# A change to a kernel

A Trainium2 kernel in raw Bass. Each change is traced through the code before it is run; then its result is given, and at the end why.

## The inputs

From the reference program:

~~~python
kernel_name = 'mk_gnn_resnorm_d2_gnn_r8_e57a64'
~~~

The reference program's inputs, by name, type and shape:

~~~text
x: float32 [12500, 64]
src: int32 [400000]
dst: int32 [400000]
L0_gnn_W1: float32 [128, 64]
L0_gnn_b1: float32 [64]
L0_gnn_W2: float32 [64, 64]
L0_gnn_b2: float32 [64]
L1_gnn_W: float32 [64, 256]
L1_gnn_att_src: float32 [1, 4, 64]
L1_gnn_att_dst: float32 [1, 4, 64]
L1_gnn_bias: float32 [64]
~~~

## The kernel

This version passes the check below. Parts that the changes do not touch are left out, as marked.

~~~python
import concourse.bass as bass
from concourse import mybir
from contextlib import ExitStack
N, E, D, H = 12500, 400000, 64, 4
P = 128
NB = -(-N // P)
LAST = N - (NB - 1) * P
TG = 8
GE = TG * P
GS = 8
TS = TG * GS
NT = E // P
NG = -(-E // GE)
NS = -(-NG // GS)
G = NS * GS
T = G * TG
EP = T * P
XW = D + 1 + H
UW = H * (D + 1)
YW = UW + H + 1
BIG = 2.0 ** 100
STEPS = G + NB - 1
AHEAD = 2 * GS - 1
PAST = AHEAD + 1
BF = 3 * D
PADNODE = 1000000
NC = -(-NT // P)
RL = NT - (NC - 1) * P
NU = -(-NC // 4)
NCH = 7
BC = NB // NCH
PAIRS = NB // 2
LENT = (TS - 1, 0)
LOAD = 8
FOURS = -(-NB // 4)
XCUT = [0, 32, 64, NB]
QCUT = [0, 32, 64, 80, NB]
EPS = 1e-5
def build(nc, x, src, dst, W1, b1, W2, b2, W, att_src, att_dst, bias, out, q_dram, x_dram, srcT_dram,
          dstT_dram, flag_dram):
    f32, i32, bf16 = mybir.dt.float32, mybir.dt.int32, mybir.dt.bfloat16
    ALU, ACT, AX = mybir.AluOpType, mybir.ActivationFunctionType, mybir.AxisListType
    ds = bass.ds
    ctx = ExitStack()
    with ctx:
        def sb(name, shape, dt=f32):
            return ctx.enter_context(nc.sbuf_tensor(name, shape, dt))
        def sem(name):
            return ctx.enter_context(nc.semaphore(name))
        state = sb("state", [P, NB * UW])
        big = sb("big", [P, 2 * TS * XW + NB * XW])
        x1 = big[:, 2 * TS * XW:].rearrange("p (b d) -> p b d", d=XW)
        Mx = x1[:, :, D + 1:XW]
        S = sb("S", [P, 5 * TG, P], bf16)
        ST = sb("ST", [P, TG, P], bf16)
        Y = sb("Y", [P, TG, YW])
        rowD = sb("rowD", [P, GE], i32)
        rowX = sb("rowX", [P, GE + 1])
        rowR = rowX[0:32, :]
        rowA = sb("rowA", [P, GE])
        rowF = rowA[0:32, :]
        idx = sb("idx", [P, 2, TS], i32)
        dstc = sb("dstc", [P, 2, TS])
        edgeM = sb("edgeM", [P, 2 * TS, H])
        edgeE = sb("edgeE", [P, 2 * TS, H + 1])
        edgeA = sb("edgeA", [P, TG, 32])
        ident = sb("ident", [P, P])
        identb = sb("identb", [P, P], bf16)
        iotaf = rowX[:, 0:P]
        blk = sb("blk", [P, NB])
        Bt = sb("Bt", [1, AHEAD + G + 2], i32)
        adst = sb("adst", [P, NB, H])
        adp = sb("adp", [P, NB, 3, H], bf16)
        adx = sb("adx", [P, TG, H])
        zz = sb("zz", [P, 2, TG, H])
        lz = sb("lz", [P, 2, TG, H])
        dw = sb("dw", [P, TG, H])
        few = sb("few", [P, 8 * H + 2 + TG // 2])
        nz = few[:, 0:3 * H].rearrange("p (a h) -> p a h", h=H)
        mnew = few[:, 3 * H:4 * H]
        dd = few[:, 4 * H:6 * H].rearrange("p (a h) -> p a h", h=H)
        ee = few[:, 6 * H:8 * H].rearrange("p (a h) -> p a h", h=H)
        warm = few[:, 8 * H:8 * H + 2]
        rel = few[:, 8 * H + 2:8 * H + 2 + TG // 2].bitcast(bf16)
        Tm = sb("Tm", [P, H, D + 1])
        usum = Tm[:, 0, 0:D]
        wsb = rowA[:, 0:H * D]
        attb = rowA[:, H * D:3 * H * D].rearrange("p (a c) -> p a c", a=2)
        w1 = rowA[0:D + 1, 3 * H * D:3 * H * D + 2 * D]
        va2 = rowA[:, 3 * H * D + 2 * D:3 * H * D + 2 * D + 4 * H]
        mv = edgeA[:, :, :].rearrange("p j c -> p (j c)")
        mean, var = mv[:, 0:NB], mv[:, NB:2 * NB]
        max_flat = edgeM[:, :, :].rearrange("p t h -> p (t h)")
        edge_flat = edgeE[:, :, :].rearrange("p t h -> p (t h)")
        b2q = max_flat[0:3, 2 * P:2 * P + TG * D // 2].bitcast(bf16)
        wf = max_flat[:, 0:2 * D].rearrange("p (a d) -> p a d", a=2)
        biasb = edge_flat[:, 400:400 + D]
        w2d = edge_flat[:, 2 * D + 2:4 * D + 2]
        onesb = edge_flat[0:3, 4 * D + 2:4 * D + 2 + P // 2].bitcast(bf16)
        Yf = Y[:, :, :].rearrange("p t d -> p (t d)")
        b2r = Yf[0:1, 0:2 * TG * D].rearrange("p (a c) -> p a c", a=2)
        b2p = Yf[0:1, 2 * TG * D:2 * TG * D + 3 * TG * D // 2].bitcast(bf16).rearrange("p (k c) -> p k c", k=3)
        pu = ctx.enter_context(nc.psum_tensor("pu", [P, 2 * 512], f32))
        ps = [ctx.enter_context(nc.psum_tensor(f"ps{i}", [P, 512], f32)) for i in range(6)]
        ps += [pu[:, 0:512], pu[:, 512:1024]]
        iotas = [ps[3][:, 0:P], ps[5][:, 0:P]]
        wb = ps[1][:, 0:TG * H].rearrange("p (t h) -> p t h", h=H)
        x0 = state[:, 0:NB * D].rearrange("p (b d) -> p b d", d=D)
        pq = state[:, NB * D:4 * NB * D].bitcast(bf16).rearrange("p (x b k d) -> p x b k d", x=2, k=3, d=D)
        acc = state[:, :].rearrange("p (b h d) -> p b h d", h=H, d=D + 1)
        g0 = big[:, 0:TS * BF].bitcast(bf16).rearrange("p (t k d) -> p t k d", k=3, d=D)
        g0r = big[:, 0:TS * BF].bitcast(bf16).rearrange("p (t d) -> p t d", d=BF)
        g1 = big[:, 0:2 * TS * XW].rearrange("p (t d) -> p t d", d=XW)
        h1 = Yf[:, 0:TG * D].rearrange("p (t d) -> p t d", d=D)
        az1 = Yf[:, TG * D:2 * TG * D].rearrange("p (t d) -> p t d", d=D)
        az2 = Yf[:, 2 * TG * D:3 * TG * D]
        h2 = ps[1][:, :]
        h2p = rowX[:, 0:3 * TG * D // 2].bitcast(bf16).rearrange("p (k c) -> p k c", k=3)
        h1T = rowA[:, 0:4 * P].rearrange("p (t e) -> p t e", e=P)
        Sf = S[:, 3 * TG:5 * TG, :].rearrange("p t n -> p (t n)").bitcast(f32).rearrange("p (t n) -> p t n", n=P)
        FLAGS = E // P
        edges = big[:, 2 * TS * (BF // 2):2 * TS * (BF // 2) + FLAGS + 1]
        rows_i = big[:, 0:NC * P].bitcast(i32)
        rows_f = big[:, NC * P:2 * NC * P]
        srcT = big[:, 2 * NC * P:2 * NC * P + T].bitcast(i32)
        dstT = big[:, 2 * NC * P + T:2 * NC * P + 2 * T]
# ... lines 127 to 144 left out
        LAGS = [{"rel": 0, "S": 0, "stp": 0, "sts": 0, "z0": 0, "z1": 0, "az0": 0,
                 "az1": 0, "h0": 1, "h1": 1, "htp": 1, "hts": 1, "z2": 1, "az2": 1,
                 "h2": 2, "hi": 2, "rest": 2, "mid": 2, "lo": 3, "U": 3, "us": 4, "acc": 4},
                {"rel": 0, "S": 0, "stp": 0, "sts": 1, "ad": 1, "adx": 2, "zz": 2,
                 "lz": 2, "dw": 2, "w": 2, "sf0": 2, "sf1": 3, "y0": 3, "y1": 3, "U0": 3, "U1": 3, "nz": 4,
                 "nl": 4, "np": 4, "mnew": 4, "dd": 4, "e": 4, "mb": 4, "tm": 4, "old": 5, "acc": 5}]
        L = [{n: sem(f"l{l}_{n}") for n in LAGS[l]} for l in range(2)]
        class Turn:
            def __init__(self, eng, l, sn, r=0, b=0, tail=-1):
                self.eng, self.l, self.sn, self.r, self.b, self.tail = eng, l, sn, r, b, tail
                self.values = {}
            def has(self, lag):
                return lag > self.tail
            def after(self, stage, back):
                if back not in self.values:
                    value = self.sn + (PAST + 1 - back)
                    self.values[back] = value if isinstance(value, int) else self.eng.snap(value)
                self.eng.wait_ge(L[self.l][stage], self.values[back])
        class Past:
            def __init__(self, eng, name, n, top):
                self.eng, self.top = eng, top
                self.regs = [eng.alloc_register(f"{name}{j}") for j in range(n)]
                for x in self.regs:
                    eng.reg_mov(x, 0)
            def back(self, n):
                return self.eng.snap(self.regs[n - 1], min_val=0, max_val=self.top)
            def push(self, value):
                for a, b in zip(self.regs[::-1], self.regs[-2::-1]):
                    self.eng.reg_mov(a, b)
                self.eng.reg_mov(self.regs[0], value)
        def tails(eng, l, turn):
            for k in range(max(LAGS[l].values())):
                turn(Turn(eng, l, STEPS + k, tail=k))
        def prime(eng, l, names):
            for n in names.split():
                eng.sem_inc(L[l][n], PAST - LAGS[l][n])
# ... lines 181 to 196 left out
        def supers(eng, body):
            with eng.Fori(0, NS // 2) as q:
                body(q * 2, q, 0)
                body(q * 2 + 1, q, 1)
            if NS % 2:
                body(NS - 1, NS // 2, 0)
        def apart(eng):
            eng.sem_inc(idle, 1)
        class Walk:
            def __init__(self, eng, name):
                self.eng = eng
                self.first, self.last, self.ahead = [eng.alloc_register(f"{name}_{x}") for x in ("first", "last", "ahead")]
                eng.reg_mov(self.first, 0)
                eng.reg_mov(self.last, self.block(AHEAD + 1))
                eng.reg_mov(self.ahead, 0)
            def block(self, at):
                return self.eng.value_load(Bt[0:1, ds(at, 1)], min_val=0, max_val=NB - 1)
# ... lines 214 to 227 left out
            def steps(self, l, i, turn, arrive=None, between=None):
                apart(self.eng)
                with self.eng.Fori(0, GS if between is None else GS - 1) as r:
                    self.group(l, i, r, turn, arrive)
                if between is not None:
                    between()
                    apart(self.eng)
                    self.group(l, i, GS - 1, turn, arrive)
        @block.sync
        def _(sp):
# ... lines 238 to 249 left out
            for h in range(2):
                sp.dma_start(wsb[h * D:(h + 1) * D, :], W[:, :]).then_inc(s["load"], 16)
            sp.dma_start(biasb[:, :], bias.rearrange("(a d) -> a d", a=1).to_broadcast([P, D])).then_inc(s["load"], 16)
            sp.dma_start(attb[:, 0, :], att_src.rearrange("a h d -> a (h d)").to_broadcast([P, H * D])
                         ).then_inc(s["load"], 16)
            sp.dma_start(attb[:, 1, :], att_dst.rearrange("a h d -> a (h d)").to_broadcast([P, H * D])
                         ).then_inc(s["load"], 16)
            def q_chunk(k):
                sp.wait_ge(tab0["v"], -(-QCUT[k + 1] // 4))
                sp.dma_start(q_dram.rearrange("(b p) d -> p b d", p=P)[:, QCUT[k]:QCUT[k + 1], :],
                             pq[:, 1, QCUT[k]:QCUT[k + 1], :, :].rearrange("p b k d -> p b (k d)")
                             ).then_inc(s["q_out"], 16)
# ... lines 262 to 280 left out
            def chunk(l, i, half):
                sp.wait_ge(gdone, i + (l * NS + 1))
                sp.dma_start(idx[:, half, :], srcT_dram[:, ds(i * TS, TS)]).then_inc(idx_in[half], 16)
                sp.wait_ge(fredge_flatd, i + (l * NS + 1))
                sp.dma_start(dstc[:, half, :], dstT_dram[:, ds(i * TS, TS)]).then_inc(dst_in[half], 16)
            numbers = [rowD[32:33, k * P:(k + 1) * P] for k in range(2)]
            picked = [sp.alloc_register(f"row{j}") for j in range(LOAD)]
            def row_numbers(l, i, half):
                sp.dma_start(numbers[half], src[ds(i * GE * GS + LENT[l] * P, P)].rearrange("(a e) -> a e", a=1)
                             ).then_inc(row_no[half], 16)
            def buffer_free(l, i):
                r = LENT[l] // TG
                gone = sp.value_load(Bt[0:1, ds(i * GS + r, 1)], min_val=0, max_val=NB - 1)
                sp.wait_ge(L[l]["y1" if l else "z1"], sp.snap(i * GS + gone + (r + PAST - AHEAD)))
            def fetch_rows(l, half, lo, hi):
                for a in range(lo, hi, LOAD):
                    sp.reg_load(picked, numbers[half][:, a:a + LOAD])
                    for j in range(LOAD):
                        row = sp.snap(picked[j], min_val=0, max_val=N - 1)
                        o = (g1 if l else g0r)[a + j:a + j + 1, half * TS + LENT[l], :]
                        sp.dma_start(o, (x_dram if l else q_dram)[ds(row, 1), :]).then_inc(rows_here[l][half][j % 2], 16)
            ROWCUT = [min(P, LOAD * -(-P * r // (LOAD * (GS - 1)))) for r in range(GS)]
# ... lines 303 to 390 left out
                    def steps_before(r):
                        gone = pool.value_load(Bt[0:1, ds(i * GS + r, 1)], min_val=0, max_val=NB - 1)
                        return pool.snap(i * GS + gone + (r + PAST - AHEAD))
# ... lines 394 to 410 left out
        def _(dve):
            v = nc.vector
            count = [0]
            def link(ins):
                count[0] += 1
                ins.then_inc(vch, 1)
                dve.wait_ge(vch, count[0])
# ... lines 418 to 438 left out
            def rows(k):
                dve.wait_ge(s["rows_in"], 32 * (k + 1))
                if k:
                    dve.wait_ge(s["rt"], NU)
                link(v.tensor_copy(rows_f[:, 0:(NC - 1) * P], rows_i[:, 0:(NC - 1) * P]))
                v.tensor_copy(rows_f[0:RL, (NC - 1) * P:NC * P],
                              rows_i[0:RL, (NC - 1) * P:NC * P]).then_inc(s["rf"], 1)
# ... lines 446 to 459 left out
            def four(ap, n):
                return ap[:, 0:n * P].rearrange("p (b x d) -> p x b d", x=2, d=D)
# ... lines 462 to 480 left out
            def hv(ap, h):
                return ap[:, h * 4:(h + 1) * 4, :]
            def places(k, half):
                k.after("S", 1)
                v.tensor_scalar(rel[:, :], dstc[:, half, ds(k.r * TG, TG)], blk[:, ds(k.b, 1)], None,
                                ALU.subtract).then_inc(L[k.l]["rel"], 1)
            def onehot(k, buf):
                k.after("rel", 0)
                v.tensor_tensor(S[:, ds(buf, TG), :], iotas[k.l][:, :].unsqueeze(1).to_broadcast([P, TG, P]),
                                rel[:, :].unsqueeze(2).to_broadcast([P, TG, P]),
                                ALU.is_equal).then_inc(L[k.l]["S"], 1)
            blocks = Past(dve, "block", 4, NB - 1)
            def turn0(half):
                m = L[0]
                def turn(k):
                    if k.has(4):
                        k.after("U", 4)
                        k.after("acc", 5)
                        v.tensor_reduce(usum[:, :], ps[6][:, 0:BF].rearrange("p (k d) -> p d k", k=3),
                                        AX.X, ALU.add).then_inc(m["us"], 1)
                    if k.has(3):
                        k.after("mid", 3)
                        v.tensor_tensor(h2p[:, 2, :], h2, h2p[:, 1, :], ALU.subtract).then_inc(m["lo"], 1)
                    if k.has(0):
                        places(k, half)
                        onehot(k, (k.sn % 4) * TG)
                        k.peek()
                    elif k.has(3):
                        k.after("lo", 3)
                    if k.has(4):
                        b = blocks.back(4 - max(k.tail, 0))
                        k.after("us", 4)
                        v.tensor_tensor(x0[:, ds(b, 1), :], x0[:, ds(b, 1), :], usum[:, :].unsqueeze(1),
                                        ALU.add).then_inc(m["acc"], 1)
                    if k.has(1):
                        for h in range(2):
                            k.after(f"az{h}", 1)
                            v.tensor_tensor(hv(h1, h), ps[4 + h][:, 0:256].rearrange("p (t d) -> p t d", d=D),
                                            hv(az1, h), ALU.max).then_inc(m[f"h{h}"], 1)
                    if k.has(2):
                        k.after("az2", 2)
                        k.after("lo", 3)
                        v.tensor_tensor(h2, ps[7][:, :], az2, ALU.max).then_inc(m["h2"], 1)
                        k.after("hi", 2)
                        v.tensor_tensor(h2, h2, h2p[:, 0, :], ALU.subtract).then_inc(m["rest"], 1)
                    if k.has(0):
                        blocks.push(k.b)
                return turn
            walk0 = Walk(dve, "walk0")
            def steps0(i, q, half):
                dve.wait_ge(dst_in[half], (q + 1) * 16)
                walk0.steps(0, i, turn0(half))
                dve.sem_inc(fredge_flatd, 1)
# ... lines 534 to 546 left out
            link(v.tensor_tensor(edges[:, 0:FLAGS], whole[:, 1:FLAGS + 1], whole[:, 0:FLAGS], ALU.not_equal))
            v.tensor_scalar(edges[:, 0:FLAGS], edges[:, 0:FLAGS], -BIG, None, ALU.mult).then_inc(s["flag"], 1)
            supers(dve, steps0)
            tails(dve, 0, turn0(0))
            dve.wait_ge(L[0]["acc"], STEPS + PAST)
            prime(dve, 1, "y1")
            dve.wait_ge(s["flag_out"], 32)
            link(v.memset(x1[:, :, D:D + 1], 1.0))
            def chunk_of(ap, c):
                return ap[:, c * BC:(c + 1) * BC]
            def centre(y, c, base):
                mm = mean[:, c * BC:(c + 1) * BC]
                link(v.tensor_reduce(mm, y, AX.X, ALU.add))
                link(v.tensor_scalar(mm, mm, 1.0 / D, None, ALU.mult))
                v.tensor_tensor(y, y, mm.unsqueeze(2).to_broadcast([P, BC, D]), ALU.subtract).then_inc(centred, 1)
            def spreads(c, base):
                vv = var[:, c * BC:(c + 1) * BC]
                dve.wait_ge(squared, base + c + 1)
                link(v.tensor_reduce(vv, ln_t[c % 2], AX.X, ALU.add))
                v.tensor_scalar(vv, vv, 1.0 / D, EPS, ALU.mult, ALU.add).then_inc(spread, 1)
            def scale(y, c, base):
                vv = var[:, c * BC:(c + 1) * BC]
                dve.wait_ge(rooted, base + c + 1)
                link(v.reciprocal(vv, vv))
                v.tensor_tensor(y, y, vv.unsqueeze(2).to_broadcast([P, BC, D]), ALU.mult).then_inc(normed, 1)
            def logits(c):
                dve.wait_ge(tab1["m"], c + 1)
                po = ps[6 + c % 2][:, 0:BC * 2 * H].rearrange("p (b e) -> p b e", e=2 * H)
                v.tensor_copy(adst[:, c * BC:(c + 1) * BC, :], po[:, :, H:2 * H])
                v.tensor_copy(x1[:, c * BC:(c + 1) * BC, D + 1:XW], po[:, :, 0:H]).then_inc(tab1["v"], 1)
            centre(chunk_of(x0, 0), 0, 0)
            for c in range(NCH):
# ... lines 579 to 581 left out
                if c:
                    logits(c - 1)
                scale(chunk_of(x0, c), c, 0)
            logits(NCH - 1)
            dve.wait_ge(tab1["v"], NCH)
# ... lines 587 to 592 left out
            for h in range(H):
                link(v.tensor_copy(acc[:, :, h, :], x1[:, :, 0:D + 1]))
            dve.wait_ge(x_out, 16 * NCH)
            link(v.tensor_tensor(Mx[:, :, :], Mx[:, :, :], adst[:, :, :], ALU.add))
            link(v.scalar_tensor_tensor(Mx[:, :, :], Mx[:, :, :], 0.2, Mx[:, :, :], ALU.mult, ALU.max))
            link(v.tensor_tensor(x1[:, :, 0:D], x1[:, :, 0:D], biasb.unsqueeze(1).to_broadcast([P, NB, D]), ALU.add))
            link(v.memset(S[:, :, :], 0.0))
            link(v.tensor_copy(iotas[1][:, :], iotas[0][:, :]))
            link(v.memset(rowR[:, 0:1], -BIG))
            link(v.memset(rowR[:, GE:GE + 1], -BIG))
            link(v.memset(ps[0][:, :], 0.0))
            link(v.memset(ps[2][:, :], 0.0))
            link(v.memset(ps[6][:, :], 0.0))
            link(v.memset(ps[7][:, :], 0.0))
            link(v.memset(Y[:, :, :], 0.0))
            link(v.memset(mnew[:, :], 0.0))
            link(v.memset(warm[:, :], 0.0))
            link(v.memset(wb[:, :, :], 0.0))
            link(v.memset(Tm[:, :, :], 0.0))
            link(v.memset(ee[:, :, :], 1.0))
            dve.sem_inc(sgv, 1)
            prime(dve, 1, "rel S adx zz lz dw y0 nz nl np mnew dd old acc")
            dve.sem_inc(clean, 1)
            def arrived(i, q, half):
                dve.wait_ge(gath[half], q * (16 * (TS - 1)) + 16 * (TS - 1))
                for a in range(2):
                    dve.wait_ge(rows_here[1][half][a], q * (8 * P) + 8 * P)
                dve.sem_inc(gdone, 1)
                gt = g1[:, half * TS:(half + 1) * TS, D + 1:XW].rearrange("p (g j) h -> p j h g", j=TG)
                v.tensor_copy(edgeA[:, :, :].rearrange("p j (h g) -> p j h g", h=H), gt).then_inc(sgv, 1)
                dve.wait_ge(row_in, i * (16 * H) + 16 * H)
                v.tensor_scalar(rowF[0:GS, :], rowR[0:GS, 1:GE + 1], -1.0, None, ALU.is_lt).then_inc(sgv, 1)
            def maxima(i, half):
                def lk(n, ins):
                    ins.then_inc(dvs, 1)
                    dve.wait_ge(dvs, i * 4 + n)
                dve.wait_ge(sgp, i * 2 + 1)
                pf = [ps[3][0:32, :], ps[4][0:32, :]]
                for h in range(2):
                    lk(1 + h, v.tensor_tensor_scan(pf[h], rowR[:, h * 512:h * 512 + 512], pf[h],
                                                   -BIG if h == 0 else pf[0][:, 511:512], ALU.add, ALU.max))
                rowM = rowD[0:32, :].bitcast(f32)
                for h in (1, 0):
                    a = v.tensor_tensor_scan(rowM[:, h * 512:h * 512 + 512][:, ::-1],
                                             rowR[:, h * 512 + 1:h * 512 + 513][:, ::-1], pf[h][:, ::-1],
                                             -BIG if h == 1 else rowM[:, 512:513], ALU.add, ALU.max)
                    a.then_inc(sgv, 1)
                    if h:
# ... lines 641 to 645 left out
                v.tensor_copy(edgeM[:, own, :].rearrange("p (g j) h -> p j h g", j=TG), pm).then_inc(dvs, 1)
                v.tensor_scalar(edgeE[:, own, H].rearrange("p (g j) -> p j g", j=TG), fl, BIG, None, ALU.mult)
                dve.wait_ge(dvs, i * 4 + 3)
                lk(4, v.tensor_tensor(edgeE[:, own, 0:H].rearrange("p (g j) h -> p j h g", j=TG),
                                      edgeM[:, own, :].rearrange("p (g j) h -> p j h g", j=TG), fl.unsqueeze(2).to_broadcast([P, TG, H, GS]), ALU.mult))
                dve.sem_inc(sgv, 1)
            tiles = Past(dve, "tile", 3, 2 * TS - TG)
            blocks1 = Past(dve, "blk", 5, NB - 1)
            def weigh(k, h, at):
                k.after(f"U{h}", 4)
                rows = slice(h * 4, h * 4 + 4)
                v.tensor_tensor(Y[:, rows, 0:UW].rearrange("p t (h d) -> p t h d", h=H),
                                g1[:, ds(at + h * 4, 4), 0:D + 1].unsqueeze(2).to_broadcast([P, 4, H, D + 1]),
                                wb[:, rows, :].unsqueeze(3).to_broadcast([P, 4, H, D + 1]),
                                ALU.mult).then_inc(L[1][f"y{h}"], 1)
            def turn1(half):
                m = L[1]
                def turn(k):
                    t = max(k.tail, 0)
                    if k.has(3):
                        at = tiles.back(3 - t)
                        k.after("w", 3)
                        weigh(k, 0, at)
                    if k.has(0):
                        k.peek()
                    if k.has(5):
                        ab = acc[:, ds(blocks1.back(5 - t), 1), :, :].rearrange("p b h d -> p (b h) d")
                        k.after("e", 5)
                        v.tensor_tensor(ab, ab, ee[:, 0, :].unsqueeze(2).to_broadcast([P, H, D + 1]), ALU.mult
                                        ).then_inc(m["old"], 1)
                    if k.has(3):
                        weigh(k, 1, at)
                    if k.has(5):
                        k.after("old", 5)
                        k.after("tm", 5)
                        v.tensor_tensor(ab, ab, Tm[:, :, :], ALU.add).then_inc(m["acc"], 1)
                    if k.has(2):
                        here = tiles.back(2 - t)
                        zf = zz[:, :, :, :].rearrange("p a t h -> p (a t h)")
                        k.after("ad", 2)
                        v.tensor_reduce(adx[:, :, :],
                                        ps[2][:, 0:TG * 3 * H].rearrange("p (t k h) -> p t h k", k=3, h=H),
                                        AX.X, ALU.add).then_inc(m["adx"], 1)
                    if k.has(4):
                        b = blocks1.back(4 - t)
                        mb = Mx[:, ds(b, 1), :]
                        ends = pu[:, ds((k.sn % 2) * 512, YW)]
                        k.after("U1", 4)
                        v.tensor_tensor(nz[:, 0:1, :], ends[:, UW:UW + H].unsqueeze(1), adst[:, ds(b, 1), :],
                                        ALU.add).then_inc(m["nz"], 1)
                    if k.has(2):
                        k.after("adx", 2)
                        v.tensor_tensor(zz[:, 0], g1[:, ds(here, TG), D + 1:XW], adx[:, :, :], ALU.add)
                        v.tensor_tensor(zz[:, 1], edgeM[:, ds(here, TG), :], adx[:, :, :], ALU.add
                                        ).then_inc(m["zz"], 1)
                    if k.has(4):
                        k.after("nz", 4)
                        v.scalar_tensor_tensor(nz[:, 1, :], nz[:, 0, :], 0.2, nz[:, 0, :], ALU.mult, ALU.max
                                               ).then_inc(m["nl"], 1)
                    if k.has(2):
                        k.after("zz", 2)
                        v.scalar_tensor_tensor(lz[:, :, :, :].rearrange("p a t h -> p (a t h)"), zf, 0.2, zf,
                                               ALU.mult, ALU.max).then_inc(m["lz"], 1)
                    if k.has(4):
                        k.after("nl", 4)
                        v.scalar_tensor_tensor(nz[:, 2, :], ends[:, UW + H:YW].to_broadcast([P, H]), -BIG,
                                               nz[:, 1, :], ALU.add, ALU.add).then_inc(m["np"], 1)
                    if k.has(2):
                        k.after("lz", 2)
                        v.tensor_tensor(dw[:, :, :], lz[:, 0], lz[:, 1], ALU.subtract).then_inc(m["dw"], 1)
                    if k.has(4):
                        k.after("np", 4)
                        v.tensor_tensor(mnew[:, :].unsqueeze(1), nz[:, 2:3, :], mb, ALU.max
                                        ).then_inc(m["mnew"], 1)
                    if k.has(0):
                        places(k, half)
                    if k.has(4):
                        k.after("mnew", 4)
                        v.tensor_tensor(dd[:, 0:1, :], mb, mnew[:, :].unsqueeze(1), ALU.subtract)
                        v.tensor_tensor(dd[:, 1, :], nz[:, 2, :], mnew[:, :], ALU.subtract).then_inc(m["dd"], 1)
                    if k.has(0):
                        k.after("sf1", 3)
                        onehot(k, (k.sn % 3) * TG)
                        tiles.push(k.r * TG + half * TS)
                        blocks1.push(k.b)
                return turn
            walk1 = Walk(dve, "walk1")
            def steps1(i, q, half):
                maxima(i, half)
                dve.wait_ge(dst_in[half], (q + 1 + (NS - NS // 2 if half == 0 else NS // 2)) * 16)
                last = isinstance(i, int) and i == NS - 1
                walk1.steps(1, i, turn1(half), between=None if last else lambda: arrived(i + 1, q + half, 1 - half))
                dve.sem_inc(fredge_flatd, 1)
            arrived(0, 0, 0)
            supers(dve, steps1)
            tails(dve, 1, turn1(0))
            dve.wait_ge(L[1]["acc"], STEPS + PAST)
            link(v.tensor_scalar(Mx[:, :, :], acc[:, :, :, D], 1e-16, None, ALU.add))
            link(v.reciprocal(Mx[:, :, :], Mx[:, :, :]))
            link(v.tensor_scalar(Mx[:, :, :], Mx[:, :, :], 1.0 / H, None, ALU.mult))
            def heads(j):
                if j >= 4:
                    dve.wait_ge(fin["tp"], j - 3)
                v.tensor_tensor(o2[j % 4].rearrange("p (b h d) -> p b h d", b=2, h=H), acc[:, j * 2:j * 2 + 2, :, 0:D],
                                Mx[:, j * 2:j * 2 + 2, :].unsqueeze(3).to_broadcast([P, 2, H, D]), ALU.mult
                                ).then_inc(fin["st"], 1)
            def residual(g):
                n = min(8, NB - g * 8)
                dve.wait_ge(fin["m"], g * 4 + n // 2)
                v.tensor_tensor(x1[:, g * 8:g * 8 + n, 0:D], x1[:, g * 8:g * 8 + n, 0:D],
                                ps[6 + g % 2][:, 0:n * D].rearrange("p (b d) -> p b d", d=D), ALU.add
                                ).then_inc(fin["v"], 1)
# ... lines 758 to 773 left out
        def _(pe):
            t_ = nc.tensor
            pe.wait_ge(s["idn"], 2)
            def index_rows(k, q):
                pe.wait_ge(s["rf"], k + 1)
                u = k * NU + q
                if u >= 2:
                    pe.wait_ge(s["rc"], u - 1)
                for c in range(q * 4, min(q * 4 + 4, NC)):
                    n = P if c < NC - 1 else RL
                    last = t_.transpose(ps[u % 2][:, c % 4 * P:c % 4 * P + n], rows_f[0:n, c * P:c * P + P],
                                        ident[0:n, 0:n])
                last.then_inc(s["rt"], 1)
# ... lines 787 to 811 left out
            def transposes(k, buf):
                k.after("S", 0)
                k.after("sts", 1)
                hot = S[:, ds(buf, TG), :]
                o = ps[0][:, :].bitcast(bf16)
                for t in range(TG):
                    last = t_.transpose(o[:, t * P:t * P + P], hot[:, t, :], identb[:, :])
                last.then_inc(L[k.l]["stp"], 1)
            def turn0(half):
                m = L[0]
                def turn(k):
                    if k.has(3):
                        buf = ((k.sn + 1) % 4) * TG
                        hot = S[:, ds(buf, TG), :]
                        k.after("lo", 3)
                        k.after("us", 4)
                        for t in range(TG):
                            last = t_.matmul(ps[6][:, 0:BF].rearrange("p (k d) -> p k d", k=3), hot[:, t, :],
                                             h2p[:, :, t * D:t * D + D], start=(t == 0), stop=(t == TG - 1))
                        last.then_inc(m["U"], 1)
                    if k.has(0):
                        transposes(k, (k.sn % 4) * TG)
                    if k.has(1):
                        k.after("hts", 2)
                        for h in range(2):
                            k.after(f"h{h}", 1)
                            for j in range(2):
                                last = t_.transpose(ps[2][:, (h * 2 + j) * P:(h * 2 + j) * P + P],
                                                    h1[:, h * 4 + 2 * j:h * 4 + 2 * j + 2, :]
                                                    .rearrange("p t d -> p (t d)"), ident[:, :])
                        last.then_inc(m["htp"], 1)
                    if k.has(0):
                        k.after("sts", 0)
                        for h in range(2):
                            for j in range(3):
                                t_.matmul(ps[4 + h][:, 0:256], identb[:, :],
                                          g0[:, ds(k.r * TG + (half * TS + 4 * h), 4), j, :], start=(j == 0),
                                          stop=False, skip_group_check=True)
                            for t in range(4):
                                for j in range(3):
                                    last = t_.matmul(ps[4 + h][:, t * D:t * D + D], ST[:, h * 4 + t, :],
                                                     pq[:, 0, ds(k.b, 1), j, :], start=False,
                                                     stop=(t == 3 and j == 2), skip_group_check=True)
                            last.then_inc(m[f"z{h}"], 1)
                        k.peek()
                    if k.has(1):
                        k.after("h2", 2)
                        t_.matmul(ps[7][:, :], onesb[:, :], b2q[:, :], start=True, stop=False,
                                  skip_group_check=True)
                        k.after("hts", 1)
                        for j in range(4):
                            last = t_.matmul(ps[7][:, j * P:j * P + P], h1T[:, j, :], w2d[:, :], start=False,
                                             stop=(j == 3), skip_group_check=True)
                        last.then_inc(m["z2"], 1)
                return turn
            walk0 = Walk(pe, "pe_walk0")
            def steps0(i, q, half):
                walk0.steps(0, i, turn0(half), lambda g: pe.wait_ge(ready, g + 1))
# ... lines 870 to 894 left out
            def turn_logits(i):
                pe.wait_ge(sgv, i * 5 + 2)
                apart(pe)
                for j in range(TG):
                    last = t_.transpose(ps[3 + j // 4][0:32, (j % 4) * P:(j % 4) * P + P], edgeA[:, j, :], ident[:, :])
                last.then_inc(sgp, 1)
# ... lines 901 to 906 left out
                                 rowF[0:GS, j * P:(j + 1) * P], ident[0:GS, 0:GS])
                for h in (1, 0):
                    if h == 0:
                        pe.wait_ge(sgv, i * 5 + 5)
                        apart(pe)
                    for j in range(h * 4, h * 4 + 4):
                        last = t_.transpose(ps[4][:, j * 32:j * 32 + 32], rowM[:, j * P:(j + 1) * P], ident[0:32, 0:32])
                last.then_inc(sgp, 1)
            pe_blocks = Past(pe, "pe_block", 1, NB - 1)
            def sums(k, h):
                k.after(f"sf{h}", 3)
                k.after(f"y{h}", 3)
                bank = pu[:, ds(((k.sn + 1) % 2) * 512, YW)]
                for t in range(h * 4, h * 4 + 4):
                    last = t_.matmul(bank, Sf[:, t, :], Y[:, t, :], start=(t == 0), stop=(t == 7))
                last.then_inc(L[1][f"U{h}"], 1)
            def turn(k):
                if k.has(3):
                    k.after("tm", 5)
                    sums(k, 0)
                if k.has(1):
                    dests = adp[:, ds(pe_blocks.back(1 - max(k.tail, 0)), 1), :, :].rearrange("p b k h -> p (b k h)")
                    k.after("adx", 2)
                    k.after("sts", 1)
                    for t in range(TG):
                        last = t_.matmul(ps[2][:, t * 3 * H:(t + 1) * 3 * H], ST[:, t, :], dests,
                                         start=True, stop=True)
                    last.then_inc(L[1]["ad"], 1)
                if k.has(3):
                    sums(k, 1)
                if k.has(0):
                    k.after("S", 0)
                    k.after("sts", 1)
                    o = ps[0][:, :].bitcast(bf16)
                    hot = S[:, ds((k.sn % 3) * TG, TG), :]
                    for t in range(TG):
                        last = t_.transpose(o[:, t * P:t * P + P], hot[:, t, :], identb[:, :])
                    last.then_inc(L[1]["stp"], 1)
                    pe_blocks.push(k.b)
                    k.peek()
            walk1 = Walk(pe, "pe_walk1")
            def steps1(i, q, half):
                turn_maxima(i)
                walk1.steps(1, i, turn, between=None if isinstance(i, int) and i == NS - 1 else lambda: turn_logits(i + 1))
# ... lines 951 to 975 left out
        def _(act):
            a_ = nc.scalar
            with nc.allow_non_contiguous_dma(reason="one destination per group"):
                act.dma_start(Bt[0:1, AHEAD:AHEAD + NG], dst.rearrange("(g e) -> g e", e=64)[0::GE // 64, 0:1]
                              .rearrange("g e -> e g")).then_inc(s["b_ld"], 16)
            def rows(k):
                a = (src, dst)[k]
                if k:
                    act.wait_ge(s["rf"], 1)
                act.dma_start(rows_i[:, 0:(NC - 1) * P].rearrange("p (c e) -> p c e", e=P),
                              a[0:(NC - 1) * P * P].rearrange("(c p e) -> p c e", p=P, e=P)
                              ).then_inc(s["rows_in"], 16)
                act.dma_start(rows_i[0:RL, (NC - 1) * P:NC * P],
                              a[(NC - 1) * P * P:E].rearrange("(p e) -> p e", e=P)).then_inc(s["rows_in"], 16)
            def index_rows(k, q):
                act.wait_ge(s["rt"], k * NU + q + 1)
                n = min(4 * P, NT - q * 4 * P)
                a_.copy((srcT, dstT)[k][:, q * 4 * P:q * 4 * P + n], ps[(k * NU + q) % 2][:, 0:n]
                        ).then_inc(s["rc"], 1)
            def four(ap, n):
                return ap[:, 0:n * P].rearrange("p (b x d) -> p x b d", x=2, d=D)
            for k in range(FOURS + 2):
                if k < FOURS:
                    n = min(4, NB - k * 4)
                    act.wait_ge(tab0["tp"], k + 1)
                    if k >= 2:
                        act.wait_ge(tab0["m"], k - 1)
                    a_.copy(stT[k % 2][0:D, 0:n * P], ps[4 + k % 2 * 2][0:D, 0:n * P]).then_inc(tab0["tc"], 1)
                if 1 <= k <= FOURS:
                    a = k - 1
                    n = min(4, NB - a * 4)
                    act.wait_ge(tab0["m"], a + 1)
                    a_.copy(pq[:, :, a * 4:a * 4 + n, 0, :], four(ps[5 + a % 2 * 2], n)).then_inc(tab0["p0"], 1)
                if k >= 2:
                    a = k - 2
                    n = min(4, NB - a * 4)
                    act.wait_ge(tab0["r"], a + 1)
                    a_.copy(pq[:, :, a * 4:a * 4 + n, 1, :], four(res[a % 2], n)).then_inc(tab0["p1"], 1)
                if k == 2:
                    rows(0)
# ... lines 1016 to 1022 left out
            def to_sbuf(k):
                k.after("stp", 0)
                a_.copy(ST[:, :, :], ps[0][:, :].bitcast(bf16).rearrange("p (t n) -> p t n", t=TG)
                        ).then_inc(L[k.l]["sts"], 1)
            def turn0(k):
# ... lines 1028 to 1030 left out
                if k.has(2):
                    k.after("U", 3)
                    k.after("h2", 2)
                    a_.copy(h2p[:, 0, :], h2).then_inc(m["hi"], 1)
                if k.has(1):
                    k.after("htp", 1)
                    a_.copy(h1T[:, :, :], ps[2][:, :].rearrange("p (t n) -> p t n", t=4)).then_inc(m["hts"], 1)
                if k.has(2):
                    k.after("rest", 2)
                    a_.copy(h2p[:, 1, :], h2).then_inc(m["mid"], 1)
                if k.has(0):
                    for h in range(2):
                        k.after(f"z{h}", 0)
                        a_.mul(az1[:, h * 4:h * 4 + 4, :],
                               ps[4 + h][:, 0:256].rearrange("p (t d) -> p t d", d=D), 0.01
                               ).then_inc(m[f"az{h}"], 1)
                        k.peek()
                if k.has(1):
                    k.after("z2", 1)
                    a_.mul(az2, ps[7][:, :], 0.01).then_inc(m["az2"], 1)
            walk0 = Walk(act, "act_walk0")
            def steps0(i, q, half):
                walk0.steps(0, i, turn0)
# ... lines 1054 to 1057 left out
            def square(y, c, base):
                act.wait_ge(centred, base + c + 1)
                if c >= 2:
                    act.wait_ge(spread, base + c - 1)
                a_.activation(ln_t[c % 2], y, ACT.Square).then_inc(squared, 1)
            def root(c, base):
                vv = var[:, c * BC:(c + 1) * BC]
                act.wait_ge(spread, base + c + 1)
                a_.activation(vv, vv, ACT.Sqrt).then_inc(rooted, 1)
            square(x0[:, 0:BC, :], 0, 0)
            for c in range(NCH):
# ... lines 1069 to 1071 left out
                act.wait_ge(normed, c + 1)
                a_.copy(x1[:, c * BC:(c + 1) * BC, 0:D], x0[:, c * BC:(c + 1) * BC, :]).then_inc(x1_ok, 1)
                for h, us in enumerate((range(0, 4), range(4, BC // 2))):
                    act.wait_ge(tab1["tp"], c * 2 + 1 + h)
                    if c >= 2:
                        act.wait_ge(tab1["m"], c - 1)
                    a_.copy(xT[c % 2][:, us[0] * P:(us[-1] + 1) * P], ps[4 + h][:, 0:len(us) * P]
                            ).then_inc(tab1["tc"], 1)
            act_tiles = Past(act, "act_tile", 3, 2 * TS - TG)
            act_blocks = Past(act, "act_block", 4, NB - 1)
            def ends(k, h, back):
                k.after(f"U{h}", back + 1)
                at = act_tiles.back(back - max(k.tail, 0))
                a_.copy(Y[:, h * 4:h * 4 + 4, UW:YW], edgeE[:, ds(at + h * 4, 4), :])
                a_.copy(Sf[:, h * 4:h * 4 + 4, :], S[:, ds(((k.sn + (3 - back)) % 3) * TG + 4 * h, 4), :]
                        ).then_inc(L[1][f"sf{h}"], 1)
            def turn1(half):
                m = L[1]
                def turn(k):
                    if k.has(1):
                        k.after("stp", 1)
                        a_.copy(ST[:, :, :], ps[0][:, :].bitcast(bf16).rearrange("p (t n) -> p t n", t=TG)
                                ).then_inc(m["sts"], 1)
                    if k.has(0):
                        k.peek()
                    if k.has(3):
                        ends(k, 1, 3)
                    if k.has(2):
                        k.after("dw", 2)
                        k.after("y1", 3)
                        a_.activation(wb[:, :, :], dw[:, :, :], ACT.Exp).then_inc(m["w"], 1)
                    if k.has(4):
                        k.after("dd", 4)
                        a_.activation(ee[:, :, :], dd[:, :, :], ACT.Exp).then_inc(m["e"], 1)
                        b = act_blocks.back(4 - max(k.tail, 0))
                        a_.copy(Mx[:, ds(b, 1), :], mnew[:, :].unsqueeze(1)).then_inc(m["mb"], 1)
                        k.after("e", 4)
                        for h in range(H):
                            a = a_.activation(Tm[:, h, :], pu[:, ds((k.sn % 2) * 512 + h * (D + 1), D + 1)],
                                              ACT.Copy, scale=ee[:, 1, h:h + 1])
                        a.then_inc(m["tm"], 1)
                    if k.has(2):
                        ends(k, 0, 2)
                    if k.has(0):
                        act_tiles.push(k.r * TG + half * TS)
                        act_blocks.push(k.b)
                return turn
            walk1 = Walk(act, "act_walk1")
            def steps1(i, q, half):
                a_.activation(warm[:, 1:2], warm[:, 0:1], ACT.Exp)
                walk1.steps(1, i, turn1(half))
            prime(act, 1, "sts w sf0 sf1 e mb tm")
            act.wait_ge(clean, 2)
            act.wait_ge(sgv, 6)
            supers(act, steps1)
            tails(act, 1, turn1(0))
            ready_at = {(c * BC + BC - 1) // 8 * 4 + 5: c for c in range(NCH)}
            for j in range(max(ready_at) + 2):
                if j < PAIRS:
                    act.wait_ge(fin["tp"], j + 1)
                    if j >= 2:
                        act.wait_ge(fin["m"], j - 1)
                    a_.copy(Sf[:, j % 2 * 4:j % 2 * 4 + 4, :], ps[4 + j % 2][:, :].rearrange("p (t n) -> p t n", t=4)
                            ).then_inc(fin["tc"], 1)
                if j in ready_at:
# ... lines 1137 to 1140 left out
_IN = ["x", "src", "dst", "L0_gnn_W1", "L0_gnn_b1", "L0_gnn_W2", "L0_gnn_b2", "L1_gnn_W", "L1_gnn_att_src",
       "L1_gnn_att_dst", "L1_gnn_bias"]
def kernel(**inputs):
# ... lines 1144 to 1150 left out
    for name in _IN:
        a = _np.ascontiguousarray(inputs[name])
        arrays["in_" + name] = a
        args.append(nc.dram_tensor("in_" + name, a.shape, _mybir.dt.from_np(a.dtype), kind="ExternalInput").ap())
    args.append(nc.dram_tensor("out_0", (N, D), f32, kind="ExternalOutput").ap())
    for name, shape, dt in (("q_dram", (NB * P, BF), _mybir.dt.bfloat16), ("x_dram", (NB * P, XW), f32),
                            ("srcT_dram", (P, T), i32), ("dstT_dram", (P, T), f32), ("flag_dram", (EP,), f32)):
        args.append(nc.dram_tensor(name, shape, dt, kind="Internal").ap())
# ... lines 1159 to 1162 left out
~~~

## The check

Each version is built for the chip and then run in the instruction-level simulator with its race detector on. The run must end, and the outputs must be finite and agree with the reference within bounds. A version can fail by a data race, a semaphore race, a deadlock, NaN or inf, wrong values, a read of memory that it has not written, or a refusal by the build. The simulator fills memory that was never written with NaN and refuses most reads of bytes that still belong to an earlier tile. The race detector takes semaphore waits and drains, with what follows from them, as order. Queue order serves between TensorE's matmuls and transposes, except in the row-tile case below; on another engine it does not order a compute instruction's write after an earlier compute instruction's read, whatever the distance. It also counts as data races, when nothing orders them, two engines on one PSUM bank and 32-partition quadrant, reads included; two matmuls from different row tiles of one tiling mode into one bank and quadrant; and two Pool instructions in which different Q7 cores both read or both write the same 16 partitions, the cores being counted from each operand's start partition. A wait on an engine's compute instruction covers its earlier compute instructions. Most reads of SBUF or PSUM bytes last written under another tensor's name are refused, padding included.

## Change 1, to the kernel above

~~~diff
--- before.py
+++ after.py
@@ -71,7 +71,6 @@
         Bt = sb("Bt", [1, AHEAD + G + 2], i32)
         adst = sb("adst", [P, NB, H])
         adp = sb("adp", [P, NB, 3, H], bf16)
-        adx = sb("adx", [P, TG, H])
         zz = sb("zz", [P, 2, TG, H])
         lz = sb("lz", [P, 2, TG, H])
         dw = sb("dw", [P, TG, H])
@@ -82,8 +81,7 @@
         ee = few[:, 6 * H:8 * H].rearrange("p (a h) -> p a h", h=H)
         warm = few[:, 8 * H:8 * H + 2]
         rel = few[:, 8 * H + 2:8 * H + 2 + TG // 2].bitcast(bf16)
-        Tm = sb("Tm", [P, H, D + 1])
-        usum = Tm[:, 0, 0:D]
+        usum = sb("usum", [P, D])
         wsb = rowA[:, 0:H * D]
         attb = rowA[:, H * D:3 * H * D].rearrange("p (a c) -> p a c", a=2)
         w1 = rowA[0:D + 1, 3 * H * D:3 * H * D + 2 * D]
@@ -105,6 +103,8 @@
         ps += [pu[:, 0:512], pu[:, 512:1024]]
         iotas = [ps[3][:, 0:P], ps[5][:, 0:P]]
         wb = ps[1][:, 0:TG * H].rearrange("p (t h) -> p t h", h=H)
+        keep = ps[1][:, TG * H:TG * H + H]
+        adx = ps[2][:, TG * 4 * H:TG * 5 * H].rearrange("p (t h) -> p t h", h=H)
         x0 = state[:, 0:NB * D].rearrange("p (b d) -> p b d", d=D)
         pq = state[:, NB * D:4 * NB * D].bitcast(bf16).rearrange("p (x b k d) -> p x b k d", x=2, k=3, d=D)
         acc = state[:, :].rearrange("p (b h d) -> p b h d", h=H, d=D + 1)
@@ -608,7 +608,7 @@
             link(v.memset(mnew[:, :], 0.0))
             link(v.memset(warm[:, :], 0.0))
             link(v.memset(wb[:, :, :], 0.0))
-            link(v.memset(Tm[:, :, :], 0.0))
+            link(v.memset(keep, 1.0))
             link(v.memset(ee[:, :, :], 1.0))
             dve.sem_inc(sgv, 1)
             prime(dve, 1, "rel S adx zz lz dw y0 nz nl np mnew dd old acc")
@@ -665,20 +665,21 @@
                     if k.has(3):
                         at = tiles.back(3 - t)
                         k.after("w", 3)
+                        k.after("e", 5)
                         weigh(k, 0, at)
                     if k.has(0):
                         k.peek()
                     if k.has(5):
                         ab = acc[:, ds(blocks1.back(5 - t), 1), :, :].rearrange("p b h d -> p (b h) d")
-                        k.after("e", 5)
-                        v.tensor_tensor(ab, ab, ee[:, 0, :].unsqueeze(2).to_broadcast([P, H, D + 1]), ALU.mult
+                        v.tensor_tensor(ab, ab, keep.unsqueeze(2).to_broadcast([P, H, D + 1]), ALU.mult
                                         ).then_inc(m["old"], 1)
                     if k.has(3):
                         weigh(k, 1, at)
                     if k.has(5):
                         k.after("old", 5)
                         k.after("tm", 5)
-                        v.tensor_tensor(ab, ab, Tm[:, :, :], ALU.add).then_inc(m["acc"], 1)
+                        tm = pu[:, ds(((k.sn + 1) % 2) * 512, UW)].rearrange("p (h d) -> p h d", h=H)
+                        v.tensor_tensor(ab, ab, tm, ALU.add).then_inc(m["acc"], 1)
                     if k.has(2):
                         here = tiles.back(2 - t)
                         zf = zz[:, :, :, :].rearrange("p a t h -> p (a t h)")
@@ -922,11 +923,11 @@
                 last.then_inc(L[1][f"U{h}"], 1)
             def turn(k):
                 if k.has(3):
-                    k.after("tm", 5)
+                    k.after("acc", 5)
                     sums(k, 0)
                 if k.has(1):
                     dests = adp[:, ds(pe_blocks.back(1 - max(k.tail, 0)), 1), :, :].rearrange("p b k h -> p (b k h)")
-                    k.after("adx", 2)
+                    k.after("zz", 2)
                     k.after("sts", 1)
                     for t in range(TG):
                         last = t_.matmul(ps[2][:, t * 3 * H:(t + 1) * 3 * H], ST[:, t, :], dests,
@@ -1102,13 +1103,14 @@
                         a_.activation(wb[:, :, :], dw[:, :, :], ACT.Exp).then_inc(m["w"], 1)
                     if k.has(4):
                         k.after("dd", 4)
-                        a_.activation(ee[:, :, :], dd[:, :, :], ACT.Exp).then_inc(m["e"], 1)
+                        a_.activation(keep, dd[:, 0, :], ACT.Exp)
+                        a_.activation(ee[:, 1, :], dd[:, 1, :], ACT.Exp).then_inc(m["e"], 1)
                         b = act_blocks.back(4 - max(k.tail, 0))
                         a_.copy(Mx[:, ds(b, 1), :], mnew[:, :].unsqueeze(1)).then_inc(m["mb"], 1)
                         k.after("e", 4)
                         for h in range(H):
-                            a = a_.activation(Tm[:, h, :], pu[:, ds((k.sn % 2) * 512 + h * (D + 1), D + 1)],
-                                              ACT.Copy, scale=ee[:, 1, h:h + 1])
+                            u = pu[:, ds((k.sn % 2) * 512 + h * (D + 1), D + 1)]
+                            a = a_.activation(u, u, ACT.Copy, scale=ee[:, 1, h:h + 1])
                         a.then_inc(m["tm"], 1)
                     if k.has(2):
                         ends(k, 0, 2)
~~~

### Trace

1. The hunks in order.
- The SBUF tensors `adx` and `Tm` go; `usum` becomes its own [P, 64] tensor.
- `keep` is `ps[1]` columns 32 to 35, beside `wb` in columns 0 to 31. `adx` is `ps[2]` columns 128 to 159.
- The memset of `Tm` becomes `memset(keep, 1.0)`.
- DVE `turn1`: `k.after("e", 5)` moves from the `k.has(5)` block to the first `k.has(3)` block. `old` reads `keep`, and `acc` adds `tm` straight from a `pu` bank.
- PE: `sums(k, 0)` waits on `acc` 5 instead of `tm` 5; the `ad` matmuls wait on `zz` 2 instead of `adx` 2.
- ACT: exp writes `keep` and `ee[:, 1, :]` separately. The `Tm` activations now scale `pu` in place.

2. Meaning of a wait. `prime` gives a stage PAST - lag, with AHEAD = 15 and PAST = 16. `after(stage, back)` waits for sn + 17 - back. A stage increments once a turn, so the wait means that the stage has finished step sn - back, done in turn sn - back + lag. NG = 391, NS = 49, G = 392, NB = 98, so STEPS = 489. `tails` adds turns k = 0 to 4 with sn = 489 + k, and `has(lag)` is `lag > self.tail`.

3. Space and names. SBUF loses 32 + 260 words per partition and gains 64, so it shrinks. `usum` is written by the `us` reduce before the `x0` add reads it, behind `k.after("us", 4)`. `ps[1]`, `ps[2]` and `pu` keep their tensor names.

4. Operand legality. `zz` reads one PSUM input (`adx`), `old` one (`keep`), `acc` one (`tm`). The Trainium skill's PSUM page allows a VectorE instruction at most one PSUM tensor input and asks for 4-byte writes; all of these are fp32. Columns 128 to 159 and 32 to 35 fit a 512-column bank. No refusal follows here.

5. `adx` in bank `ps[2]`. The PE `ad` matmuls write columns 0 to 95. Does PE meet the DVE there? At turn sn PE handles step sn - 1 after `zz` of step sn - 2, whose increment follows the reduce and both `zz` adds. The reduce waits for `ad` 2. Both directions are closed, so the `adx` data is not needed across steps.

6. New waits and deadlock. DVE reaches `zz` of turn sn needing `ad` from PE turn sn - 1, `U1` 4 from PE turn sn - 1, and `tm` 5 from ACT turn sn - 1. `acc` of turn sn needs the same kind of things. PE turn sn needs `acc`, `y0` and `zz` from DVE turn sn. None of those depends on PE turn sn, so no cycle forms.

7. `pu` banks. With s the step, U writes bank (sn + 1) % 2 at sn = s + 3, which is s % 2. ACT uses sn % 2 at s + 4, again s % 2; `acc` uses (sn + 1) % 2 at s + 5, also s % 2. ACT scales after `dd`, which follows `np`, the last DVE read of `ends` for that step. `acc` waits for `tm` 5. PE rewrites the bank for step s + 2 after `acc` of step s. The in-place scaling stays between these. The first trips read `ps[6]` and `ps[7]`, both set to 0.0, so dummy steps add zero.

8. `keep` in the main loop. At DVE turn sn, `weigh(k, 0, at)` waits for `w` 3 and `e` 5, both from ACT turn sn - 1. `e` sits on the second exp and so covers the `keep` write before it. Then come `old` and `weigh(k, 1, at)`. ACT turn sn writes `wb` only after `y1` 3, which covers `old`, and writes `keep` after `dd` 4. DVE turn sn + 1 reads only after `e` of ACT turn sn. At turn 0, `e` needs 12 and the prime gives 16 - 4 = 12, with `keep` set to 1.0. Main turns 0 to 488 are ordered both ways, as is a middle turn.

9. Tail turns. `old` sits under `k.has(5)`, but its `e` wait now sits under `k.has(3)`. Do both hold in every tail? For k = 0, 1, 2, 3 > k holds and the wait is issued; at k = 2, sn = 491, it asks for 503. At k = 3, sn = 492: `has(3)` is 3 > 3, false, so the wait is skipped. `has(5)` is true, and `old` reads `keep`. The value needed would have been 492 + 12 = 504.

10. Does another wait close it? `e` reaches 12 + 489 = 501 after the main turns, then 502, 503 and 504 after ACT tails 0, 1 and 2. So the `keep` write needed is ACT tail 2's, started behind `k.after("dd", 4)`, the DVE's last increment of tail 2. After that `dd`, the DVE skips `has(0)` and enters tail 3, where `old` comes first. Its earlier waits in tail 2 were `w` 3, `e` 5, `U0` 4, `U1` 4 and `tm` 5, which reach ACT tail 1 at most, plus its own `old`, `nz`, `nl`, `np` and `mnew`. `blocks1.back` only reads a register. `k.after("tm", 5)` in tail 3 comes after `old`, before `acc`.

11. So in tail 3 the DVE read of `ps[1]` columns 32 to 35 and ACT's exp write to the same columns have no order between them. `old` may take the previous step's factor, and the two engines may meet in one bank and quadrant. The PSUM page says the hardware does not arbitrate such a meeting but raises a collision error. Tail 4 repeats it: ACT tail 3 still has `has(4)` and writes `keep` after `dd`, while DVE tail 4 skips `has(3)` and reads without the wait.

12. Remaining places, briefly. Reads of `mb` by `mnew` stay behind `tm` 5, which follows the `mb` copy on ACT. `ee[:, 1, :]` is read on ACT behind `k.after("e", 4)`.

13. Weighing. Space, operand rules, the `adx` bank, the `pu` banks and the main loop's `keep` all close. The misplaced guard in tails 3 and 4 is missing on every schedule, since the turns are emitted statically, and nothing earlier was found to fail. The forecast is a data race between ACT's `keep` write and the DVE's `old` read during the layer's drain.

Verdict before the run: it fails with a data race (chance of passing: 4 in 100).

### Result

The version failed with a data race.

~~~text
PsumBankConflict: PSUM bank conflict (core 0): Activation WRITE(ps1) and the earlier DVE READ(ps1) both use PSUM bank 3, partitions 0-31, and nothing orders them: the earlier instruction is DVE instruction #13395 and engine Activation is only synchronized with DVE instructions through #13394.
Prior Instruction I-11259 : DVE TensorTensor out=[dt.float32@state_set:R[DVE_tmp_11264][[25480, 128], [1, 260]]] in=[dt.float32@state_set:R[DVE_tmp_11264][[25480, 128], [1, 260]], dt.float32@ps1_set+32:[[512, 128], [1, 4], [0, 65]]] op=AluOpType.mult  update:S[l1_old]++1
Current Instruction I-15699 : ACT Activation wait:S[l1_dd]>=504 out=[dt.float32@ps1_set+32:[[512, 128], [1, 4]]] in=[dt.float32@few_set+16:[[38, 128], [1, 4]], 0, 1, 0] func=ActivationFunctionType.Exp 
Prior Instruction Traceback:
  File 
~~~

## Trying a fix

Steps 9 to 11 found this. `l1_dd`>=504 is 491 + 13, so the Activation Exp into ps1 at +32 belongs to ACT tail 2. The DVE `l1_old` multiply, #13395, is tail 3's and follows #13394. This repair gives `old` its own `e` wait and keeps the one before `weigh`.

~~~diff
--- before.py
+++ after.py
@@ -672,4 +672,5 @@
                     if k.has(5):
                         ab = acc[:, ds(blocks1.back(5 - t), 1), :, :].rearrange("p b h d -> p (b h) d")
+                        k.after("e", 5)
                         v.tensor_tensor(ab, ab, keep.unsqueeze(2).to_broadcast([P, H, D + 1]), ALU.mult
                                         ).then_inc(m["old"], 1)
~~~

Tails 3 and 4 now wait for `e` at 504 and 505, which ACT tails 2 and 3 supply from `dd` of DVE tails 2 and 3 minus nothing later, so no cycle forms. Each next `keep` write waits for a `dd` after `old`. In the main turns the wait repeats one already met. The remaining risk is a fault behind the first, in the in-place `pu` scaling or `adx` in `ps[2]`; both recount as ordered, tails included. Chance of passing: 91 in 100.

The patched version passed the check.

The run confirms that the added `e` wait removes the race and that no fault hidden behind it shows in the check; the patched version was not run on a chip. It cures the fault: tails 3 and 4 gain the order they lacked. Where `has(3)` also holds, the second wait repeats the first and orders nothing new. No part of the change is given up.

## Why change 1 failed

The deciding rule comes from the Trainium skill's PSUM page: accesses by two engines to one bank and quadrant must be ordered. Before the change the factor lay in SBUF, and its wait stood under `k.has(5)` beside its reader. A chip can be harmed: where the two accesses meet in time, that page gives a `PSUM_COLLISION` error and wrong reads, and `old` may also take the previous step's factor (not run).

The trace in hindsight. Steps 9 to 11 decided it, and they hold. Recounted: STEPS is 489, and `e` stands at 501 after the main turns. The message settles the race in tail 3, down to the neighbouring instructions `dd` and `old`. The repeat in tail 4 follows from the code, not from the message, and the same added wait removes it. The patched version, which differs from the failing one only in that wait, settles for the checker the doubts closed about the `adx` bank, the in-place scaling of `pu` and the main loop. The code that numbers the main turns lies in left-out lines, but the printed final wait for `acc` at `STEPS + PAST` (11 + 489 + 5 = 505) and the message's 504 agree with the count of 489.

To carry over. When a wait moves from one guarded block to another in a pipelined turn, compare the two guards on every tail turn: a wait under `has(3)` is not issued for a reader under `has(5)` once the tail reaches 3, so another wait must then order that reader.
